# A change to a kernel

A Trainium2 kernel in raw Bass. Each change is traced through the code before it is run; then its result is given, and at the end why.

## The inputs

From the reference program:

~~~python
kernel_name = 'mk_gnn_preln_d4_gnn_r32_9dce5c'
~~~

The reference program's inputs, by name, type and shape:

~~~text
x: float32 [3125, 256]
src: int32 [53125]
dst: int32 [53125]
edge_type_8: int32 [53125]
edge_weight: float32 [53125]
L0_gnn_weight: float32 [256, 256]
L1_gnn_weight: float32 [8, 8192]
L2_gnn_Wq: float32 [256, 256]
L2_gnn_Wk: float32 [256, 256]
L2_gnn_Wv: float32 [256, 256]
L2_gnn_Wo_w: float32 [256, 256]
L2_gnn_Wo_b: float32 [256]
L2_gnn_ln1_g: float32 [256]
L2_gnn_ln1_b: float32 [256]
L2_gnn_ln2_g: float32 [256]
L2_gnn_ln2_b: float32 [256]
L2_gnn_ffn_w1: float32 [256, 512]
L2_gnn_ffn_b1: float32 [512]
L2_gnn_ffn_w2: float32 [512, 256]
L2_gnn_ffn_b2: float32 [256]
L3_gnn_W: float32 [8, 256, 32]
L3_gnn_a: float32 [8, 64]
~~~

## The kernel

This version passes the check below. Parts that the changes do not touch are left out, as marked.

~~~python
from contextlib import ExitStack
import concourse.bass as bass
from concourse import mybir
from concourse.alu_op_type import AluOpType as ALU
ACT = mybir.ActivationFunctionType
AX = mybir.AxisListType
F32 = mybir.dt.float32
I32 = mybir.dt.int32
BF16 = mybir.dt.bfloat16
P = 128
N = 3125
D = 256
# ... lines 13 to 16 left out
NT = N // NP
NTP = NT + 1
EC = -(-E // P)
ET = (E + NT * (P - 1)) // P + 1
G = 5
NG = 4
ITER = ET // (G * NG)
# ... lines 24 to 31 left out
T = G * NG
MW = D + H
assert ET == ITER * G * NG and N == NT * NP
class Link:
    def __init__(self, eng, sem):
        self.eng, self.sem, self.n = eng, sem, 0
    def __call__(self, ins):
        self.n += 1
        ins.then_inc(self.sem, 1)
        self.eng.wait_ge(self.sem, self.n)
def build(nc, x, src, dst, edge_type_8, edge_weight, L0_gnn_weight, L1_gnn_weight, L2_gnn_Wq, L2_gnn_Wk,
# ... lines 43 to 51 left out
    rel_table = dram("rel_table", [NTP * NP * H, D])
    key_table = dram("key_table", [NTP * NP, D])
    value_table = dram("value_table", [NTP * NP, D])
    wh_table = dram("wh_table", [NTP * NP, D])
    s1_table = dram("s1_table", [NTP * NP, H])
    score_rows = dram("score_rows", [SQ * H, P])
    prob_rows = dram("prob_rows", [SQ * H, P])
    with top:
        def sb(ctx, name, shape, dt=F32):
            return ctx.enter_context(nc.sbuf_tensor(name, shape, dt))
# ... lines 62 to 74 left out
        X = sb(top, "X", [NP, NTP, D])
        acc = sb(top, "acc", [NP, NTP, MW])
        table = sb(top, "table", [NP, NTP, D])
        ident = sb(top, "ident", [P, P])
        iota_f = sb(top, "iota_f", [P, P])
        iota_p = sb(top, "iota_p", [P, 1])
        ones = sb(top, "ones", [P, P])
        own_s = sb(top, "own_s", [1, ET], I32)
        own_d = sb(top, "own_d", [1, ET], I32)
        meta = sb(top, "meta", [P, ET, 4])
        rel_idx = sb(top, "rel_idx", [P, ET], I32)
        src_idx = sb(top, "src_idx", [P, ET], I32)
        slot_idx = sb(top, "slot_idx", [P, ET], I32)
        ldst = sb(top, "ldst", [P, ET])
        lsrc = sb(top, "lsrc", [P, ET])
        rstd = sb(top, "rstd", [NP, NTP])
        nmr = sb(top, "nmr", [NP, NTP])
        def constants_and_edges():
            with ExitStack() as c:
                srcn, dstn, typn = (sb(c, n, [P, EC], I32) for n in ("srcn", "dstn", "typn"))
# ... lines 95 to 100 left out
                before = sb(c, "before", [P, P])
# ... lines 102 to 116 left out
                offs = sb(c, "offs", [1, ET], I32)
# ... lines 118 to 120 left out
                (s_set, s_in, s_const, s_ch, s_pe, s_cnt, s_end, s_rows, s_seq, s_x, s_ld, s_off, s_ready, s_tr, s_trc,
                 s_fill, s_ld2) = (sem(c, "e_" + n) for n in
                            "set in const ch pe cnt end rows seq x ld off ready tr trc fill ld2".split())
                q = ET // 4
                tiles = edges.rearrange("e (o f) -> e o f", o=1)
                def load_rows(eng, half, done):
                    with eng.Fori(0, ET // 8) as i:
                        js = [i * 8 + (half * 4 + k) for k in range(4)]
                        at = [eng.value_load(offs[0:1, bass.ds(j, 1)], min_val=0, max_val=E) for j in js]
                        for j, off in zip(js, at):
                            eng.dma_start(meta[:, bass.ds(j, 1), :], tiles[bass.ds(off, P), :, :]).then_inc(done, 16)
                with nc.Block() as block:
# ... lines 133 to 138 left out
                    def _(pool):
# ... lines 140 to 142 left out
                        k(g.iota(iota_f[:, :], [[1, P]], base=0, channel_multiplier=0, **exact))
# ... lines 144 to 147 left out
                        k(g.affine_select(out=before[:, :], in_=ones[:, :], pattern=[[1, P]], compare_op=ALU.is_gt,
                                          fill=0.0, base=0, channel_multiplier=-1))
                        k(g.affine_select(out=upto[:, :], in_=ones[:, :], pattern=[[1, P]], compare_op=ALU.is_ge,
                                          fill=0.0, base=0, channel_multiplier=-1))
                        k(g.affine_select(out=ident[:, :], in_=ident[:, :], pattern=[[1, P]], compare_op=ALU.not_equal,
                                          fill=1.0, base=0, channel_multiplier=-1))
                    @block.sync
                    def _(sp):
# ... lines 156 to 167 left out
                        with sp.Fori(0, ITER) as i:
# ... lines 169 to 183 left out
                        sp.wait_ge(s_seq, 16 * (3 + ITER + 8))
# ... lines 185 to 207 left out
                    def _(dve):
# ... lines 209 to 239 left out
                        with dve.Fori(0, NT) as b:
                            at = b * 6 + n0
                            tile = iota_f[:, bass.ds(b, 1)]
# ... lines 243 to 277 left out
                        with dve.Fori(0, NT) as b:
                            v.tensor_scalar(tmp[:, :], bins[:, :], iota_f[:, bass.ds(b, 1)], first[:, bass.ds(b, 1)],
# ... lines 280 to 318 left out
        def moments(of, tag):
            with ExitStack() as c:
                st = sb(c, tag + "st", [NP, NTP, 6])
                s_st, s_sq, s_ch = (sem(c, tag + n) for n in ("s_st", "s_sq", "s_ch"))
                with nc.Block() as block:
                    @block.vector
                    def _(dve):
                        v = nc.vector
                        with dve.Fori(0, NTP) as t:
                            v.bn_stats(st[:, bass.ds(t, 1), :].rearrange("p t f -> p (t f)"),
                                       of[:, bass.ds(t, 1), 0:D].rearrange("p t f -> p (t f)")).then_inc(s_st, 1)
                        dve.wait_ge(s_st, NTP)
# ... lines 331 to 346 left out
        def project(tag, w, width, units, put, store=None, copies=2, stores=1, rows=None):
            with ExitStack() as c:
# ... lines 349 to 351 left out
                pT = [ps(c, f"{tag}pT{s}", [P, 2, 256]) for s in range(2)]
                pO = [ps(c, f"{tag}pO{s}", [P, banks * 512]) for s in range(2)]
                s_h, s_t, s_c, s_o, s_e, s_d = ([sem(c, f"{tag}{n}{s}") for s in range(2)]
                                                for n in ("s_h", "s_t", "s_c", "s_o", "s_e", "s_d"))
                U, C = units, copies
# ... lines 357 to 366 stand in the diff
                                else:
                                    nc.scalar.activation(h[:, s, :], rows[:, bass.ds(t, 1), 0:D].rearrange("p t f -> p (t f)"),
                                                         ACT.Copy).then_inc(s_h[s], 1)
# ... lines 370 to 393 stand in the diff
                                        for k, rhs in parts:
                                            ins = nc.tensor.matmul(pO[z][0:NP, n0:n1], hT[:, s, k, :], rhs,
                                                                   start=k == parts[0][0], stop=k == parts[-1][0])
# ... lines 397 to 418 stand in the diff
            with ExitStack() as c:
                wt = sb(c, "w0", [P, 2, D])
                load_all([(wt[:, :, :], L0_gnn_weight.rearrange("(k p) n -> p k n", p=P))], "w0")
                moments(X, "a0")
# ... lines 423 to 429 stand in the diff
        def layer1_in():
            with ExitStack() as c:
                wt = sb(c, "w1", [P, 2, H, P])
                ry = sb(c, "ry", [NP, 2, H, 2, P])
                s_z = sem(c, "w1z")
# ... lines 435 to 440 left out
                load_all([(wt[(b % 4) * DH:(b % 4 + 1) * DH, b // 4, :, (b % 4) * DH:(b % 4 + 1) * DH], blocks[b])
                          for b in range(H)], "w1")
                moments(X, "a1")
                def w(u, n0, n1):
                    return [(u, wt[:, u, n0 // P:n1 // P, :])]
# ... lines 446 to 453 stand in the diff
                            nc.scalar.activation(o, i, ACT.Copy).then_inc(s_e[u], 1)
                        else:
                            nc.vector.tensor_copy(o, i).then_inc(s_e[u], 1)
# ... lines 457 to 463 stand in the diff
        def layer2_in():
            with ExitStack() as c:
                wt = sb(c, "w2", [P, 2, 3 * D])
                kv = sb(c, "kv", [NP, 2, 2 * D])
                load_all([(wt[:, :, i * D:(i + 1) * D], a.rearrange("(k p) n -> p k n", p=P))
                          for i, a in enumerate((L2_gnn_Wk, L2_gnn_Wv, L2_gnn_Wq))], "w2")
# ... lines 470 to 485 stand in the diff
                project("d2", whole(wt), 3 * D, 1, put, store, stores=2)
        def layer3_in():
            with ExitStack() as c:
                wt = sb(c, "w3", [P, 2, D + 2 * H])
                av = sb(c, "av", [P, H, 2 * DH])
# ... lines 491 to 501 left out
                            for i in range(2):
                                go(nc.vector.tensor_tensor(wa[:, :, :], wt[:, k, 0:D].rearrange("p (h d) -> p h d", h=H),
                                                           av[:, :, i * DH:(i + 1) * DH], ALU.mult))
                                go(nc.vector.tensor_reduce(wt[:, k, D + i * H:D + (i + 1) * H], wa[:, :, :], AX.X, ALU.add))
                moments(X, "a3")
# ... lines 507 to 520 stand in the diff
                project("d3", whole(wt), D + 2 * H, 1, put, store, stores=2)
        def load_all(pairs, tag):
            with ExitStack() as c:
                s_l = sem(c, tag + "ld")
                with nc.Block() as block:
# ... lines 526 to 530 left out
        def add_sums(tag):
            with ExitStack() as c:
                s_a = sem(c, tag + "a")
                with nc.Block() as block:
                    @block.vector
                    def _(dve):
                        nc.vector.tensor_tensor(X[:, 0:NT, :], X[:, 0:NT, :], acc[:, 0:NT, 0:D], ALU.add).then_inc(s_a, 1)
                        dve.wait_ge(s_a, 1)
                        nc.vector.memset(acc[:, :, :], 0.0).then_inc(s_a, 1)
        regs = {e.engine: [e.alloc_register(f"own_{k}_{i}") for i in range(G)]
                for k, e in (("pe", nc.tensor), ("dve", nc.vector))}
        def owners(eng, own, it, q, hi):
            eng.reg_load(regs[eng.engine], own[0:1, bass.ds(it * T + q * G, G)])
            return [eng.snap(r, min_val=0, max_val=hi) for r in regs[eng.engine]]
        def scatter_by_source():
            with ExitStack() as c:
                bl = sb(c, "bl", [NP, NG, G * P])
                oht = sb(c, "oht", [NP, NG, G * P])
# ... lines 549 to 554 stand in the diff
                    sem(c, "sc_" + n) for n in "oht_made idx_made expanded messaged s_d".split())
                with nc.Block() as block:
                    @block.sync
                    def _(sp):
                        with sp.Fori(0, ITER) as it:
# ... lines 560 to 564 left out
                    def _(dve):
                        v = nc.vector
                        dve.sem_inc(oht_made, NG)
                        with dve.Fori(0, ITER) as it:
                            for q in range(NG):
                                dve.wait_ge(bl_in[q], it * 16 + 16)
# ... lines 571 to 577 stand in the diff
                    @block.tensor
                    def _(pe):
                        pe.sem_inc(expanded, T)
                        with pe.Fori(0, ITER) as it:
                            for q in range(NG):
                                own = owners(pe, own_d, it, q, NT)
                                pe.wait_ge(oht_made, it * NG + (NG + q + 1))
                                for i in range(G):
                                    n = q * G + i
                                    pe.wait_ge(messaged, it * T + (T + n - 1))
                                    nc.tensor.matmul(pE[n % 2][:, 0:D], oht[:, q, i * P:(i + 1) * P],
                                                     table[:, bass.ds(own[i], 1), :], start=True, stop=True
                                                     ).then_inc(expanded, 1)
                    @block.scalar
                    def _(act):
# ... lines 593 to 599 stand in the diff
                                    nc.scalar.activation(msg[:, q, i, 0:D], pE[n % 2][:, 0:D], ACT.Copy,
                                                         scale=meta[:, bass.ds(it * T + n, 1), 2]).then_inc(messaged, 1)
                    @block.gpsimd
                    def _(pool):
# ... lines 604 to 609 stand in the diff
                                pool.wait_ge(messaged, it * T + (T + (q + 1) * G))
                                pool.wait_ge(s_d, it * NG + (q + 2))
                                nc.gpsimd.tensor_tensor(dummy[:, :], dummy[:, :], dummy[:, :], ALU.add).then_inc(s_d, 1)
                                for i in range(G):
                                    nc.gpsimd.indirect_dma_start(
# ... lines 615 to 621 stand in the diff
                msg = sb(c, tag + "msg", [P, NG, G, MW])
                oh = sb(c, tag + "oh", [P, T, NP])
                idx = sb(c, tag + "idx", [P, NG, G], I32)
                prows = sb(c, tag + "prows", [10 * H, 2, P])
                pcols = sb(c, tag + "pcols", [P, T, H])
                dummy = sb(c, tag + "dummy", [1, 1], I32)
                pM = [ps(c, f"{tag}pM{i}", [P, 512]) for i in range(G)]
                pT = [ps(c, f"{tag}pT{i}", [P, 512]) for i in range(2)]
                filled = [sem(c, f"{tag}filled{q}") for q in range(NG)]
                p_in = [sem(c, f"{tag}p_in{k}") for k in range(2)]
                idx_made, oh_made, summed, added, turned, copied, prepared, s_d = (
                    sem(c, tag + n) for n in "idx_made oh_made summed added turned copied prepared s_d".split())
                table_of, index = gather or (None, None)
                fill = 16 * (G if gather else 1)
                with nc.Block() as block:
                    @block.sync
                    def _(sp):
                        if probs or not gather:
# ... lines 640 to 646 stand in the diff
                                    for q in range(NG):
                                        sp.wait_ge(summed, it * T + (q + 1) * G)
                                        sp.dma_start(msg[:, q, :, :], by_src[bass.ds((it * T + q * G) * P, G * P), :]
                                                     .rearrange("(t p) f -> p t f", p=P)).then_inc(filled[q], 16)
                    @block.gpsimd
                    def _(pool):
                        if gather:
                            nc.gpsimd.memset(dummy[:, :], 0).then_inc(s_d, 1)
                            with pool.Fori(0, ITER) as it:
                                for q in range(NG):
                                    pool.wait_ge(idx_made, it * NG + (q + 1))
                                    pool.wait_ge(summed, it * T + (q + 1) * G)
                                    pool.wait_ge(s_d, it * NG + (q + 1))
                                    nc.gpsimd.tensor_tensor(dummy[:, :], dummy[:, :], dummy[:, :], ALU.add).then_inc(s_d, 1)
                                    for i in range(G):
                                        nc.gpsimd.indirect_dma_start(
                                            msg[:, q, i, 0:D], None, table_of,
# ... lines 664 to 687 stand in the diff
                                                        ).then_inc(turned, 1)
                            for q in range(NG):
                                pe.wait_ge(filled[q], it * fill + fill)
                                pe.wait_ge(oh_made, it * NG + (q + 1))
                                for i in range(G):
                                    n = q * G + i
                                    pe.wait_ge(added, it * T + (n + 1))
                                    nc.tensor.matmul(pM[i][0:NP, 0:width], oh[:, n, :], msg[:, q, i, 0:width],
                                                     start=True, stop=True).then_inc(summed, 1)
                    @block.vector
                    def _(dve):
                        v = nc.vector
                        def add(it, q):
                            node_tile = owners(dve, own, it, q, NT)
                            for i in range(G):
                                n = q * G + i
                                dve.wait_ge(summed, it * T + (T + n + 1))
                                dve.wait_ge(added, it * T + (n + G))
# ... lines 706 to 717 stand in the diff
                                    v.tensor_copy(msg[:, q, :, D:MW], pq).then_inc(prepared, 1)
                                    place = ldst[:, at].unsqueeze(2)
                                elif gather:
                                    place = ldst[:, at].unsqueeze(2)
                                else:
                                    dve.wait_ge(filled[q], it * fill + fill)
                                    place = msg[:, q, :, D:D + 1]
                                o = oh[:, q * G:(q + 1) * G, :]
                                if weighted:
                                    for i in range(G):
                                        j = bass.ds(it * T + (q * G + i), 1)
                                        ins = v.tensor_scalar(oh[:, q * G + i, :], iota_f[:, 0:NP], ldst[:, j], meta[:, j, 2],
                                                              ALU.is_equal, ALU.mult)
                                else:
                                    ins = v.tensor_tensor(o, iota_f[:, 0:NP].unsqueeze(1).to_broadcast([P, G, NP]),
# ... lines 733 to 737 left out
        def scores(tag, table_of, width):
            dots = width == D
            with ExitStack() as c:
# ... lines 741 to 744 left out
                idx = sb(c, tag + "idx", [P, NG, G], I32)
                sc = sb(c, tag + "sc", [P, T, H])
                srow = sb(c, tag + "srow", [10 * H, 2, P])
                dummy = sb(c, tag + "dummy", [1, 1], I32)
                pE = [ps(c, f"{tag}pE{s}", [P, 512]) for s in range(4)]
                pT = [ps(c, f"{tag}pT{s}", [P, 512]) for s in range(2)]
                bl_in, gathered = ([sem(c, f"{tag}{n}{q}") for q in range(NG)] for n in ("bl_in", "gathered"))
                stored = [sem(c, f"{tag}stored{k}") for k in range(2)]
                oht_made, idx_made, expanded, scored, multiplied, turned, copied, s_d = (
                    sem(c, tag + n) for n in "oht_made idx_made expanded scored multiplied turned copied s_d".split())
                with nc.Block() as block:
                    @block.sync
                    def _(sp):
                        with sp.Fori(0, ITER) as it:
# ... lines 759 to 763 left out
                    def _(pool):
                        nc.gpsimd.memset(dummy[:, :], 0).then_inc(s_d, 1)
                        with pool.Fori(0, ITER) as it:
                            for q in range(NG):
                                pool.wait_ge(idx_made, it * NG + (q + 1))
                                pool.wait_ge(multiplied, it * T + (q + 1) * G)
                                pool.wait_ge(s_d, it * NG + (q + 1))
                                nc.gpsimd.tensor_tensor(dummy[:, :], dummy[:, :], dummy[:, :], ALU.add).then_inc(s_d, 1)
                                for i in range(G):
                                    nc.gpsimd.indirect_dma_start(
                                        rows[:, q, i, :], None, table_of,
# ... lines 775 to 787 stand in the diff
                            for q in range(NG):
                                own = owners(pe, own_d, it, q, NT)
                                pe.wait_ge(oht_made, it * NG + (NG + q + 1))
                                for i in range(G):
                                    n = q * G + i
                                    pe.wait_ge(multiplied, it * T + (T + n - 3))
                                    nc.tensor.matmul(pE[n % 4][:, 0:width], oht[:, q, i * P:(i + 1) * P],
                                                     table[:, bass.ds(own[i], 1), 0:width], start=True, stop=True
                                                     ).then_inc(expanded, 1)
                                if q == 2:
                                    turn(it, 0)
# ... lines 799 to 823 stand in the diff
                                            AX.X, ALU.add).then_inc(scored, 1)
                        with dve.Fori(0, ITER) as it:
                            for q in range(NG):
                                dve.wait_ge(bl_in[q], it * 16 + 16)
                                dve.wait_ge(expanded, it * T + (q + 1) * G)
                                v.tensor_scalar(oht[:, q, :], bl[:, q, :], iota_p[0:NP, :], None,
# ... lines 830 to 844 stand in the diff
                                            head_sums(it, n - 1)
                                    else:
                                        v.tensor_tensor(sc[:, n, :], rows[:, q, i, :], pE[n % 4][:, 0:width],
                                                        ALU.add).then_inc(multiplied, 1)
                            if dots:
                                head_sums(it, T - 1)
        def softmax(tag, floor_zero, slope, scale):
            with ExitStack() as c:
# ... lines 853 to 860 left out
                s_in, s_pe, s_ch, s_e, s_p, s_out = (sem(c, tag + n) for n in "s_in s_pe s_ch s_e s_p s_out".split())
                by_head = score_rows.rearrange("(c t h) p -> h c t p", c=CH, t=CT, h=H)
                to_head = prob_rows.rearrange("(c t h) p -> h c t p", c=CH, t=CT, h=H)
                with nc.Block() as block:
# ... lines 865 to 878 left out
                    def _(pe):
                        for d in range(2):
                            pe.wait_ge(s_e, 2 * d + 1)
# ... lines 882 to 884 left out
                            pe.wait_ge(s_e, 2 * d + 2)
                            nc.tensor.transpose(pC[:, d:d + 1], row[:, 3, :], ident[0:1, 0:1]).then_inc(s_pe, 1)
                    @block.vector
                    def _(dve):
# ... lines 889 to 896 left out
                        for d in range(2):
# ... lines 898 to 904 left out
                            v.tensor_reduce(ends[:, 2 * d + 1:2 * d + 2], mask[:, :], AX.X, ALU.min).then_inc(s_e, 1)
# ... lines 906 to 916 left out
                            v.memset(row[:, 0, :], 0.0).then_inc(s_e, 1)
# ... lines 918 to 925 left out
                        v.tensor_tensor(s[:, :], s[:, :], m[:, :], ALU.subtract).then_inc(s_e, 1)
                    @block.scalar
                    def _(act):
                        act.wait_ge(s_e, 5)
                        nc.scalar.activation(s[:, :], s[:, :], ACT.Exp).then_inc(s_p, 1)
        def divide(tag, add, least):
            with ExitStack() as c:
                s_ch = sem(c, tag + "ch")
                with nc.Block() as block:
                    @block.vector
                    def _(dve):
# ... lines 937 to 940 left out
                        for h in range(H):
                            a = acc[:, :, h * DH:(h + 1) * DH]
                            v.tensor_tensor(a, a, acc[:, :, D + h:D + h + 1].to_broadcast([NP, NTP, DH]), ALU.mult).then_inc(s_ch, 1)
                        dve.wait_ge(s_ch, 2 + H)
        def normalise(tag, to, of, func, gain=None, shift=None):
            with ExitStack() as c:
                s_n, s_ch = sem(c, tag + "n"), sem(c, tag + "ch")
                with nc.Block() as block:
                    @block.scalar
                    def _(act):
                        with act.Fori(0, NTP) as t:
# ... lines 952 to 954 left out
                    if gain is not None:
                        @block.vector
                        def _(dve):
                            go = Link(dve, s_ch)
                            dve.wait_ge(s_n, NTP)
                            wide = [NP, NTP, D]
                            go(nc.vector.tensor_tensor(to[:, :, :], to[:, :, :], gain[0:NP, :].unsqueeze(1).to_broadcast(wide), ALU.mult))
                            go(nc.vector.tensor_tensor(to[:, :, :], to[:, :, :], shift[0:NP, :].unsqueeze(1).to_broadcast(wide), ALU.add))
        def add_row(tag, to, row):
            with ExitStack() as c:
                s_ch = sem(c, tag + "ch")
                with nc.Block() as block:
                    @block.vector
                    def _(dve):
                        nc.vector.tensor_tensor(to[:, :, :], to[:, :, :], row[0:NP, :].unsqueeze(1).to_broadcast([NP, NTP, D]),
                                                ALU.add).then_inc(s_ch, 1)
                        dve.wait_ge(s_ch, 1)
        def feed_forward(w1, w2, b1):
            F = 4
            with ExitStack() as c:
                uT = sb(c, "uT", [P, 2, 2, NP])
                gT = sb(c, "gT", [P, 2, F, NP])
                u = sb(c, "u", [NP, 2, D])
                pT = [ps(c, f"ffT{s}", [P, 2, 256]) for s in range(2)]
                pH = [ps(c, f"ffH{s}", [P, F, P]) for s in range(2)]
                pO = [ps(c, f"ffO{s}", [P, 512]) for s in range(2)]
                s_u, s_t, s_c, s_h, s_g, s_o, s_a = ([sem(c, f"ff_{n}{s}") for s in range(2)]
                                                     for n in "u t c h g o a".split())
# ... lines 983 to 1031 stand in the diff
            with ExitStack() as c:
                wo = sb(c, "wo", [P, 2, D])
                vecs = sb(c, "vecs", [P, 6, D])
                w1 = sb(c, "w1f", [P, 2, 2 * D])
                w2 = sb(c, "w2f", [P, 4, D])
                b1 = sb(c, "b1f", [P, 4])
# ... lines 1038 to 1041 left out
                         + [(vecs[:, i, :], a.partition_broadcast(P)) for i, a in enumerate(
                             (L2_gnn_Wo_b, L2_gnn_ln1_g, L2_gnn_ln1_b, L2_gnn_ffn_b2, L2_gnn_ln2_g, L2_gnn_ln2_b))], "fw")
                divide("dv2", 1e-8, 0.0)
                normalise("n2", table, X, ACT.Relu)
                add_row("bo", table, vecs[:, 0, :])
# ... lines 1047 to 1053 stand in the diff
                moments(table, "m1")
                normalise("n3", table, table, ACT.Identity, vecs[:, 1, :], vecs[:, 2, :])
                feed_forward(w1, w2, b1)
                add_row("b2", table, vecs[:, 3, :])
                moments(table, "m2")
                normalise("n4", table, table, ACT.Identity, vecs[:, 4, :], vecs[:, 5, :])
                s_a = sem(c, "resid")
                with nc.Block() as block:
                    @block.vector
                    def _(dve):
                        nc.vector.tensor_tensor(X[:, :, :], X[:, :, :], table[:, :, :], ALU.add).then_inc(s_a, 1)
                        nc.vector.memset(acc[:, :, :], 0.0).then_inc(s_a, 1)
        def write_out():
            with ExitStack() as c:
                s_o = sem(c, "written")
                with nc.Block() as block:
                    @block.sync
                    def _(sp):
                        sp.dma_start(out.rearrange("(t p) f -> p t f", p=NP), X[:, 0:NT, :]).then_inc(s_o, 16)
                        sp.wait_ge(s_o, 16)
# ... lines 1074 to 1102 left out
~~~

## The check

Each version is built for the chip and then run in the instruction-level simulator with its race detector on. The run must end, and the outputs must be finite and agree with the reference within bounds. A version can fail by a data race, a semaphore race, a deadlock, NaN or inf, wrong values, a read of memory that it has not written, or a refusal by the build. The simulator fills memory that was never written with NaN and refuses most reads of bytes that still belong to an earlier tile. The race detector takes semaphore waits and drains, with what follows from them, as order. Queue order serves between TensorE's matmuls and transposes, except in the row-tile case below; on another engine it does not order a compute instruction's write after an earlier compute instruction's read, whatever the distance. It also counts as data races, when nothing orders them, two engines on one PSUM bank and 32-partition quadrant, reads included; two matmuls from different row tiles of one tiling mode into one bank and quadrant; and two Pool instructions in which different Q7 cores both read or both write the same 16 partitions, the cores being counted from each operand's start partition. A wait on an engine's compute instruction covers its earlier compute instructions. Most reads of SBUF or PSUM bytes last written under another tensor's name are refused, padding included.

## Change 1, to the kernel above

~~~diff
--- before.py
+++ after.py
@@ -357,10 +357,12 @@
                 with nc.Block() as block:
                     @block.scalar
                     def _(act):
+                        for s in range(2):
+                            act.sem_inc(s_e[s], 1)
                         with act.Fori(0, NTP // 2) as it:
                             for s in range(2):
                                 t = it * 2 + s
-                                act.wait_ge(s_t[s], it)
+                                act.wait_ge(s_t[s], it + 1)
                                 if rows is None:
                                     nc.scalar.activation(h[:, s, :], X[:, bass.ds(t, 1), :].rearrange("p t f -> p (t f)"), ACT.Relu,
                                                          bias=nmr[:, bass.ds(t, 1)], scale=rstd[:, bass.ds(t, 1)]).then_inc(s_h[s], 1)
@@ -370,24 +372,27 @@
                             put("act", act, it, pO, s_o, s_e, s_d)
                     @block.tensor
                     def _(pe):
+                        for s in range(2):
+                            pe.sem_inc(s_t[s], 1)
+                            pe.sem_inc(s_o[s], 1)
                         with pe.Fori(0, NTP // 2) as it:
                             for s in range(2):
                                 pe.wait_ge(s_h[s], it + 1)
-                                pe.wait_ge(s_c[s], it)
+                                pe.wait_ge(s_c[s], it + 1)
                                 for k in range(2):
                                     ins = nc.tensor.transpose(pT[s][:, k, 0:NP], h[:, s, k * P:(k + 1) * P], ident[0:NP, 0:NP])
                                 ins.then_inc(s_t[s], 1)
                             for s in range(2):
-                                pe.wait_ge(s_c[s], it + 1)
+                                pe.wait_ge(s_c[s], it + 2)
                                 for u in range(U):
                                     z = (s * U + u) % 2
                                     if U == 2:
                                         if s == 0:
-                                            pe.wait_ge(s_e[z], it * 2)
+                                            pe.wait_ge(s_e[z], it * 2 + 1)
                                         else:
-                                            pe.wait_ge(s_e[z], it * 2 + 1)
+                                            pe.wait_ge(s_e[z], it * 2 + 2)
                                     else:
-                                        pe.wait_ge(s_e[z], it * C)
+                                        pe.wait_ge(s_e[z], it * C + 1)
                                     for n0 in range(0, width, 512):
                                         n1 = min(width, n0 + 512)
                                         parts = w(u, n0, n1)
@@ -397,22 +402,26 @@
                                     ins.then_inc(s_o[z], 1)
                     @block.vector
                     def _(dve):
+                        for s in range(2):
+                            dve.sem_inc(s_c[s], 1)
                         with dve.Fori(0, NTP // 2) as it:
                             for s in range(2):
-                                dve.wait_ge(s_t[s], it + 1)
+                                dve.wait_ge(s_t[s], it + 2)
                                 if U == 2:
-                                    dve.wait_ge(s_o[1], it * 2)
+                                    dve.wait_ge(s_o[1], it * 2 + 1)
                                 else:
-                                    dve.wait_ge(s_o[s], it)
+                                    dve.wait_ge(s_o[s], it + 1)
                                 nc.vector.tensor_copy(hT[:, s, :, :], pT[s][:, :, 0:NP]).then_inc(s_c[s], 1)
                             put("dve", dve, it, pO, s_o, s_e, s_d)
                     if store is not None:
                         @block.sync
                         def _(sp):
+                            for s in range(2):
+                                sp.sem_inc(s_d[s], 1)
                             with sp.Fori(0, NTP // 2) as it:
                                 store(sp, it, s_e, s_d)
                             for s in range(2):
-                                sp.wait_ge(s_d[s], stores * 16 * (NTP // 2))
+                                sp.wait_ge(s_d[s], stores * 16 * (NTP // 2) + 1)
         def whole(wt):
             return lambda u, n0, n1: [(k, wt[:, k, n0:n1]) for k in range(2)]
         def layer0_in():
@@ -423,7 +432,7 @@
                 def put(who, eng, it, pO, s_o, s_e, s_d):
                     if who == "act":
                         for s in range(2):
-                            eng.wait_ge(s_o[s], it + 1)
+                            eng.wait_ge(s_o[s], it + 2)
                             nc.scalar.activation(table[:, bass.ds(it * 2 + s, 1), :].rearrange("p t f -> p (t f)"),
                                                  pO[s][0:NP, 0:D], ACT.Copy).then_inc(s_e[s], 1)
                 project("d0", whole(wt), D, 1, put, copies=1)
@@ -446,8 +455,8 @@
                 def put(who, eng, it, pO, s_o, s_e, s_d):
                     u = 0 if who == "act" else 1
                     for s in range(2):
-                        eng.wait_ge(s_o[u], it * 2 + (s + 1))
-                        eng.wait_ge(s_d[s], it * 16)
+                        eng.wait_ge(s_o[u], it * 2 + (s + 2))
+                        eng.wait_ge(s_d[s], it * 16 + 1)
                         o = ry[:, s, :, u, :]
                         i = pO[u][0:NP, :].rearrange("p (r f) -> p r f", r=H)
                         if u == 0:
@@ -457,7 +466,7 @@
                 def store(sp, it, s_e, s_d):
                     for s in range(2):
                         for u in range(2):
-                            sp.wait_ge(s_e[u], it * 2 + (s + 1))
+                            sp.wait_ge(s_e[u], it * 2 + (s + 2))
                         sp.dma_start(rel_table[bass.ds((it * 2 + s) * (NP * H), NP * H), :].rearrange("(p r) f -> p (r f)", r=H),
                                      ry[:, s, :, :, :].rearrange("p r k f -> p (r k f)")).then_inc(s_d[s], 16)
                 project("d1", w, H * P, 2, put, store)
@@ -470,16 +479,16 @@
                 moments(X, "a2")
                 def put(who, eng, it, pO, s_o, s_e, s_d):
                     for s in range(2):
-                        eng.wait_ge(s_o[s], it + 1)
+                        eng.wait_ge(s_o[s], it + 2)
                         if who == "act":
-                            eng.wait_ge(s_d[s], it * 32)
+                            eng.wait_ge(s_d[s], it * 32 + 1)
                             nc.scalar.activation(kv[:, s, :], pO[s][0:NP, 0:2 * D], ACT.Copy).then_inc(s_e[s], 1)
                         else:
                             nc.vector.tensor_copy(table[:, bass.ds(it * 2 + s, 1), :].rearrange("p t f -> p (t f)"),
                                                   pO[s][0:NP, 2 * D:3 * D]).then_inc(s_e[s], 1)
                 def store(sp, it, s_e, s_d):
                     for s in range(2):
-                        sp.wait_ge(s_e[s], it * 2 + 2)
+                        sp.wait_ge(s_e[s], it * 2 + 3)
                         rows = bass.ds((it * 2 + s) * NP, NP)
                         sp.dma_start(key_table[rows, :], kv[:, s, 0:D]).then_inc(s_d[s], 16)
                         sp.dma_start(value_table[rows, :], kv[:, s, D:2 * D]).then_inc(s_d[s], 16)
@@ -507,14 +516,14 @@
                 def put(who, eng, it, pO, s_o, s_e, s_d):
                     if who == "act":
                         for s in range(2):
-                            eng.wait_ge(s_o[s], it + 1)
-                            eng.wait_ge(s_d[s], it * 32)
+                            eng.wait_ge(s_o[s], it + 2)
+                            eng.wait_ge(s_d[s], it * 32 + 1)
                             nc.scalar.activation(wh[:, s, :], pO[s][0:NP, 0:MW], ACT.Copy).then_inc(s_e[s], 1)
                             nc.scalar.activation(table[:, bass.ds(it * 2 + s, 1), 0:H].rearrange("p t f -> p (t f)"),
                                                  pO[s][0:NP, MW:MW + H], ACT.Copy).then_inc(s_e[s], 1)
                 def store(sp, it, s_e, s_d):
                     for s in range(2):
-                        sp.wait_ge(s_e[s], it * 2 + 2)
+                        sp.wait_ge(s_e[s], it * 2 + 3)
                         rows = bass.ds((it * 2 + s) * NP, NP)
                         sp.dma_start(wh_table[rows, :], wh[:, s, 0:D]).then_inc(s_d[s], 16)
                         sp.dma_start(s1_table[rows, :], wh[:, s, D:MW]).then_inc(s_d[s], 16)
@@ -549,6 +558,7 @@
                 msg = sb(c, "msg", [P, NG, G, MW])
                 idx = sb(c, "idx", [P, NG, G], I32)
                 dummy = sb(c, "sc_dummy", [1, 1], I32)
+                counted = sb(c, "sc_counted", [1, NG])
                 pE = [ps(c, f"pE{s}", [P, 512]) for s in range(2)]
                 bl_in, scattered = ([sem(c, f"sc_{n}{q}") for q in range(NG)] for n in ("bl_in", "scattered"))
                 oht_made, idx_made, expanded, messaged, s_d = (
@@ -571,7 +581,7 @@
                                 dve.wait_ge(expanded, it * T + (q + 1) * G)
                                 v.tensor_scalar(oht[:, q, :], bl[:, q, :], iota_p[0:NP, :], None,
                                                 ALU.is_equal).then_inc(oht_made, 1)
-                                dve.wait_ge(scattered[q], it * (16 * G))
+                                dve.wait_ge(scattered[q], it * (16 * G) + 16)
                                 j = bass.ds((it * NG + q) * G, G)
                                 v.tensor_copy(msg[:, q, :, D:D + 1], lsrc[:, j].unsqueeze(2)).then_inc(idx_made, 1)
                                 v.tensor_copy(idx[:, q, :], slot_idx[:, j]).then_inc(idx_made, 1)
@@ -593,7 +603,7 @@
                         act.sem_inc(messaged, T)
                         with act.Fori(0, ITER) as it:
                             for q in range(NG):
-                                act.wait_ge(scattered[q], it * (16 * G))
+                                act.wait_ge(scattered[q], it * (16 * G) + 16)
                                 for i in range(G):
                                     n = q * G + i
                                     act.wait_ge(expanded, it * T + (T + n + 1))
@@ -604,6 +614,8 @@
                         nc.gpsimd.memset(dummy[:, :], 0).then_inc(s_d, 1)
                         nc.gpsimd.memset(msg[:, :, :, D + 1:MW], 0.0).then_inc(s_d, 1)
                         pool.wait_ge(s_d, 2)
+                        for q in range(NG):
+                            nc.gpsimd.dma_start(counted[:, q:q + 1], iota_f[0:1, q:q + 1]).then_inc(scattered[q], 16)
                         with pool.Fori(0, ITER) as it:
                             for q in range(NG):
                                 pool.wait_ge(idx_made, it * (2 * NG) + 2 * (q + 1))
@@ -615,7 +627,7 @@
                                         by_src, bass.IndirectOffsetOnAxis(ap=idx[:, q, i:i + 1], axis=0), msg[:, q, i, :], None,
                                         bounds_check=ET * P - 1, oob_is_err=False).then_inc(scattered[q], 16)
                         for q in range(NG):
-                            pool.wait_ge(scattered[q], ITER * 16 * G)
+                            pool.wait_ge(scattered[q], ITER * 16 * G + 16)
         def sum_over_edges(tag, own, gather=None, weighted=False, probs=False):
             width = MW if probs else D
             with ExitStack() as c:
@@ -640,7 +652,7 @@
                             with sp.Fori(0, ITER) as it:
                                 if probs:
                                     for k in range(2):
-                                        sp.wait_ge(turned, it * 2)
+                                        sp.wait_ge(turned, it * 2 + 1)
                                         sp.dma_start(prows[:, k, :], prob_rows[bass.ds((it * T + k * 10) * H, 10 * H), :]
                                                      ).then_inc(p_in[k], 16)
                                 if not gather:
@@ -664,24 +676,26 @@
                                             bass.IndirectOffsetOnAxis(ap=idx[:, q, i:i + 1], axis=0)).then_inc(filled[q], 16)
                     @block.scalar
                     def _(act):
+                        act.sem_inc(copied, 1)
                         if gather:
                             with act.Fori(0, ITER) as it:
                                 for q in range(NG):
-                                    act.wait_ge(filled[q], it * fill)
+                                    act.wait_ge(summed, it * T + (q + 1) * G)
                                     nc.scalar.activation(idx[:, q, :], index[:, bass.ds((it * NG + q) * G, G)],
                                                          ACT.Copy).then_inc(idx_made, 1)
                                 if probs:
                                     for k in range(2):
-                                        act.wait_ge(turned, it * 2 + (k + 1))
-                                        act.wait_ge(prepared, it * NG)
+                                        act.wait_ge(turned, it * 2 + (k + 2))
+                                        act.wait_ge(prepared, it * NG + 1)
                                         nc.scalar.activation(pcols[:, k * 10:(k + 1) * 10, :].rearrange("p t h -> p (t h)"),
                                                              pT[k][:, 0:10 * H], ACT.Copy).then_inc(copied, 1)
                     @block.tensor
                     def _(pe):
+                        pe.sem_inc(turned, 1)
                         pe.sem_inc(summed, T)
                         with pe.Fori(0, ITER) as it:
                             if probs:
-                                pe.wait_ge(copied, it * 2)
+                                pe.wait_ge(copied, it * 2 + 1)
                                 for k in range(2):
                                     pe.wait_ge(p_in[k], it * 16 + 16)
                                     nc.tensor.transpose(pT[k][:, 0:10 * H], prows[:, k, :], ident[0:10 * H, 0:10 * H]
@@ -706,12 +720,13 @@
                                 at = acc[:, bass.ds(node_tile[i], 1), 0:width]
                                 v.tensor_tensor(at, at, pM[i][0:NP, 0:width].unsqueeze(1), ALU.add).then_inc(added, 1)
                         dve.sem_inc(added, G)
+                        dve.sem_inc(prepared, 1)
                         with dve.Fori(0, ITER) as it:
                             for q in range(NG):
                                 at = bass.ds((it * NG + q) * G, G)
                                 if probs:
                                     dve.wait_ge(filled[q], it * fill + fill)
-                                    dve.wait_ge(copied, it * 2 + (q // 2 + 1))
+                                    dve.wait_ge(copied, it * 2 + (q // 2 + 2))
                                     m = msg[:, q, :, 0:D].rearrange("p g (h d) -> p g h d", h=H)
                                     pq = pcols[:, q * G:(q + 1) * G, :]
                                     v.tensor_tensor(m, m, pq.unsqueeze(3).to_broadcast([P, G, H, DH]), ALU.mult)
@@ -775,13 +790,14 @@
                                         bass.IndirectOffsetOnAxis(ap=idx[:, q, i:i + 1], axis=0)).then_inc(gathered[q], 16)
                     @block.tensor
                     def _(pe):
+                        pe.sem_inc(turned, 1)
                         pe.sem_inc(expanded, T)
                         def turn(it, k):
                             if dots:
-                                pe.wait_ge(scored, it * T + (k + 1) * 10)
+                                pe.wait_ge(scored, it * T + (k * 10 + 11))
                             else:
                                 pe.wait_ge(multiplied, it * T + (T + (k + 1) * 10))
-                            pe.wait_ge(copied, it * 2 + k)
+                            pe.wait_ge(copied, it * 2 + (k + 1))
                             nc.tensor.transpose(pT[k][0:10 * H, 0:P], sc[:, k * 10:(k + 1) * 10, :].rearrange("p t h -> p (t h)"),
                                                 ident[:, :]).then_inc(turned, 1)
                         with pe.Fori(0, ITER) as it:
@@ -799,25 +815,29 @@
                             turn(it, 1)
                     @block.scalar
                     def _(act):
+                        act.sem_inc(copied, 1)
+                        for k in range(2):
+                            act.sem_inc(stored[k], 1)
                         with act.Fori(0, ITER) as it:
                             for q in range(NG):
-                                act.wait_ge(gathered[q], it * (16 * G))
+                                act.wait_ge(multiplied, it * T + (q + 1) * G)
                                 nc.scalar.activation(idx[:, q, :], src_idx[:, bass.ds((it * NG + q) * G, G)],
                                                      ACT.Copy).then_inc(idx_made, 1)
                             for k in range(2):
-                                act.wait_ge(turned, it * 2 + (k + 1))
-                                act.wait_ge(stored[k], it * 16)
+                                act.wait_ge(turned, it * 2 + (k + 2))
+                                act.wait_ge(stored[k], it * 16 + 1)
                                 nc.scalar.activation(srow[:, k, :], pT[k][0:10 * H, 0:P], ACT.Copy).then_inc(copied, 1)
-                                act.wait_ge(copied, it * 2 + (k + 1))
+                                act.wait_ge(copied, it * 2 + (k + 2))
                                 act.dma_start(score_rows[bass.ds((it * T + k * 10) * H, 10 * H), :], srow[:, k, :]
                                               ).then_inc(stored[k], 16)
                         for k in range(2):
-                            act.wait_ge(stored[k], ITER * 16)
+                            act.wait_ge(stored[k], ITER * 16 + 1)
                     @block.vector
                     def _(dve):
                         v = nc.vector
                         dve.sem_inc(oht_made, NG)
                         dve.sem_inc(multiplied, T)
+                        dve.sem_inc(scored, 1)
                         def head_sums(it, n):
                             dve.wait_ge(multiplied, it * T + (T + n + 1))
                             v.tensor_reduce(sc[:, n, :], prod[:, n % 2, :].rearrange("p (h d) -> p h d", h=H),
@@ -830,15 +850,15 @@
                                                 ALU.is_equal).then_inc(oht_made, 1)
                                 dve.wait_ge(gathered[q], it * (16 * G) + 16 * G)
                                 if q == 0:
-                                    dve.wait_ge(turned, it * 2)
+                                    dve.wait_ge(turned, it * 2 + 1)
                                 for i in range(G):
                                     n = q * G + i
                                     dve.wait_ge(expanded, it * T + (T + n + 1))
                                     if dots:
                                         if n:
-                                            dve.wait_ge(scored, it * T + (n - 1))
+                                            dve.wait_ge(scored, it * T + n)
                                         else:
-                                            dve.wait_ge(scored, it * T)
+                                            dve.wait_ge(scored, it * T + 1)
                                         v.tensor_tensor(prod[:, n % 2, :], rows[:, q, i, :], pE[n % 4][:, 0:width],
                                                         ALU.mult).then_inc(multiplied, 1)
                                         if n:
@@ -983,49 +1003,57 @@
                 with nc.Block() as block:
                     @block.tensor
                     def _(pe):
+                        for s in range(2):
+                            for counted in (s_t[s], s_h[s], s_o[s]):
+                                pe.sem_inc(counted, 1)
                         with pe.Fori(0, NTP // 2) as it:
                             for s in range(2):
                                 pe.wait_ge(s_u[s], it + 1)
-                                pe.wait_ge(s_c[s], it)
+                                pe.wait_ge(s_c[s], it + 1)
                                 for k in range(2):
                                     ins = nc.tensor.transpose(pT[s][:, k, 0:NP], u[:, s, k * P:(k + 1) * P], ident[0:NP, 0:NP])
                                 ins.then_inc(s_t[s], 1)
                             for s in range(2):
-                                pe.wait_ge(s_c[s], it + 1)
-                                pe.wait_ge(s_g[s], it * F)
+                                pe.wait_ge(s_c[s], it + 2)
+                                pe.wait_ge(s_g[s], it * F + 1)
                                 for f in range(F):
                                     for k in range(2):
                                         ins = nc.tensor.matmul(pH[s][:, f, 0:NP], w1[:, k, f * P:(f + 1) * P], uT[:, s, k, :],
                                                                start=k == 0, stop=k == 1)
                                 ins.then_inc(s_h[s], 1)
                             for s in range(2):
-                                pe.wait_ge(s_g[s], it * F + F)
-                                pe.wait_ge(s_a[s], it)
+                                pe.wait_ge(s_g[s], it * F + (F + 1))
+                                pe.wait_ge(s_a[s], it + 1)
                                 for f in range(F):
                                     ins = nc.tensor.matmul(pO[s][0:NP, 0:D], gT[:, s, f, :], w2[:, f, :], start=f == 0, stop=f == F - 1)
                                 ins.then_inc(s_o[s], 1)
                     @block.scalar
                     def _(act):
+                        for s in range(2):
+                            act.sem_inc(s_g[s], 1)
                         with act.Fori(0, NTP // 2) as it:
                             for s in range(2):
-                                act.wait_ge(s_t[s], it)
+                                act.wait_ge(s_t[s], it + 1)
                                 nc.scalar.activation(u[:, s, :], table[:, bass.ds(it * 2 + s, 1), :].rearrange("p t f -> p (t f)"),
                                                      ACT.Copy).then_inc(s_u[s], 1)
                             for s in range(2):
-                                act.wait_ge(s_h[s], it + 1)
-                                act.wait_ge(s_o[s], it)
+                                act.wait_ge(s_h[s], it + 2)
+                                act.wait_ge(s_o[s], it + 1)
                                 for f in range(F):
                                     nc.scalar.activation(gT[:, s, f, :], pH[s][:, f, 0:NP], ACT.Gelu,
                                                          bias=b1[:, f:f + 1]).then_inc(s_g[s], 1)
                     @block.vector
                     def _(dve):
+                        for s in range(2):
+                            dve.sem_inc(s_c[s], 1)
+                            dve.sem_inc(s_a[s], 1)
                         with dve.Fori(0, NTP // 2) as it:
                             for s in range(2):
-                                dve.wait_ge(s_t[s], it + 1)
-                                dve.wait_ge(s_h[s], it)
+                                dve.wait_ge(s_t[s], it + 2)
+                                dve.wait_ge(s_h[s], it + 1)
                                 nc.vector.tensor_copy(uT[:, s, :, :], pT[s][:, :, 0:NP]).then_inc(s_c[s], 1)
                             for s in range(2):
-                                dve.wait_ge(s_o[s], it + 1)
+                                dve.wait_ge(s_o[s], it + 2)
                                 at = table[:, bass.ds(it * 2 + s, 1), :]
                                 nc.vector.tensor_tensor(at, at, pO[s][0:NP, 0:D].unsqueeze(1), ALU.add).then_inc(s_a[s], 1)
         def transformer_rest():
@@ -1047,7 +1075,7 @@
                 def put(who, eng, it, pO, s_o, s_e, s_d):
                     if who == "dve":
                         for s in range(2):
-                            eng.wait_ge(s_o[s], it + 1)
+                            eng.wait_ge(s_o[s], it + 2)
                             at = table[:, bass.ds(it * 2 + s, 1), :]
                             nc.vector.tensor_tensor(at, at, pO[s][0:NP, 0:D].unsqueeze(1), ALU.add).then_inc(s_e[s], 1)
                 project("dO", whole(wo), D, 1, put, copies=1, rows=acc)
~~~

### Trace

**Step 1. Hunks in order.**
- `project`: presets of 1 on `s_e` (scalar), `s_t` and `s_o` (tensor), `s_c` (vector) and `s_d` (sync); their waits rise by 1. `s_h` is untouched.
- `put`/`store` of layers 0 to 3: waits on `s_o`, `s_d`, `s_e` rise by 1.
- `scatter_by_source`: new `counted` [1, NG]; four Pool DMAs add 16 to `scattered[q]`; its waits rise by 16.
- `sum_over_edges`: presets on `copied`, `turned`, `prepared`; the `filled` wait before `idx` becomes a `summed` wait.
- `scores`: presets on `turned`, `copied`, `stored`, `scored`; the `gathered` wait before `idx` becomes a `multiplied` wait.
- `feed_forward`: presets on all its pairs except `s_u`.
- Last `put` (`dO`): `s_o` wait rises by 1.

**Step 2. `project`, U = 1.** Take s = 0, it = 0. Scalar passes `s_t >= 1` on the preset and writes `h`. Tensor passes `s_h >= 1` and `s_c >= 1` and transposes, so `s_t` = 2. Vector passes `s_t >= 2` and `s_o >= 1` and copies `hT`, so `s_c` = 2. Tensor passes `s_c >= 2` and `s_e >= 1`, the matmuls run, and `s_o` = 2. `put` waits `s_o >= it + 2` = 2.
At it = 12 (NTP = 26, so 13 trips) `s_t` stands at 13 before the transpose and scalar wants 13; afterwards it is 14 and vector wants 14. With C = 2, `s_e` is 1 + 24 = 25 and tensor wants 12·2 + 1 = 25. With `copies=1` it is 13 against 13. The counts fit.

**Step 3. `project`, U = 2 (layer 1).** Here z = u. Tensor at s = 0 wants `s_e[z] >= it * 2 + 1`: 1 on the first trip, 25 on the last, which is the preset plus all earlier evacuations. At s = 1 it wants one more, the s = 0 evacuation. `put` wants `s_o[u] >= it * 2 + (s + 2)`: 2 then 3 on trip 0, as the two matmul groups raise it from 1. Vector's `s_o[1] >= it * 2 + 1` covers both groups of the earlier trip. `store` wants `s_e[u]` at 2 and 3, and both are reached.

**Step 4. Can two engines' increments meet one wait?** `s_e[1]` in layer 1 is preset by scalar and raised by vector. Could vector's increment satisfy `pe.wait_ge(s_e[1], 1)`? Vector's copy waits `s_o[1] >= 2`, which needs a matmul that tensor issues after that very wait, so only the preset meets it. The same chain holds for `dO` (vector evacuates) and for layer 2 (both engines evacuate): each evacuation waits `s_o[s] >= it + 2`.

**Step 5. `s_d` mixes a 1 with DMA 16s.** The DMA guidance in the Trainium skill asks for a dedicated semaphore at zero on first DMA use, with waits at multiples of 16, because partial counts do not tell what landed. Can a partial count pass here? In layers 2 and 3, trip 0 wants 1, and no DMA has been issued before `s_e` reaches 3, which follows that wait. Trip 1 wants 33 = 1 + 32, the full count of both stores, and the next pair is issued only after that wait releases a new evacuation. Layer 1 wants 17 = 1 + 16. In layers 2 and 3 the last wait is 2·16·13 + 1 = 417, the full sum. No partial count reaches a threshold. Whether a nonzero start itself would be refused does not follow from the printed code; it stays as residual risk.

**Step 6. `scatter_by_source`.** `counted[:, q:q + 1]` is written by four DMAs at separate elements, from `iota_f` row 0, which was filled by an earlier block. SBUF to SBUF from Pool is legal, and nothing reads `counted`.
Could the counting DMA and the scatters both be in flight on `scattered[q]`? Vector waits `scattered[q] >= 16` before its two `idx_made` increments, and Pool waits `idx_made` before the scatters, so the counting DMA has landed. Trip 1 wants 96 = 16 + 80, all five scatters. The end wants ITER·80 + 16, which also closes `counted` before release. Scalar's wait has the same value before writing `msg`. Pool queues the four DMAs before its loop and waits on nothing vector holds, so there is no cycle.

**Step 7. `sum_over_edges`, the removed `filled` wait.** `idx[:, q, :]` is read by the previous trip's gathers. Does `summed >= it * T + (q + 1) * G` prove those are over? T = 20 is preset. At it = 1, q = 0 it wants 25, which is five matmuls of trip 0; tensor issued them after `pe.wait_ge(filled[q], it * fill + fill)`, the whole 80. The order follows transitively. At it = 0 it wants 5 to 20, all met by the preset.
Is there a new cycle? Scalar's trip-1 `pcols` copy now stands behind `summed` = 40, all trip-0 matmuls. The last of those wants `added >= 20`, the preset 5 plus 15 adds, so through q = 2 of trip 0. These need only trip-0 work by scalar, which is finished. The calls of `add` are among the omitted lines, but Pool already held the same `summed` wait before each gather.

**Step 8. The probs counters.** `turned` is 1, 2, 3 over trip 0; scalar wants 2 and 3, and sync wants 1 then 3. `copied` runs 1, 2, 3; vector wants 2 for q = 0, 1 and 3 for q = 2, 3; tensor wants 1 then 3. `prepared` is 1 then 5 and scalar wants 1 then 5. Each is raised only by its presetting engine.

**Step 9. `scores`.** At it = 1, q = 0, `multiplied >= 25` means five products of trip 0, made after vector's full `gathered[q]` wait. So `idx` is free to be rewritten.
`scored`: before product n, head sums through n − 2 are issued, giving 1 + (n − 1) = n; the code wants `it * T + n`. At n = 0 it wants `it * T + 1`, all earlier trips. `turn` wants 11 after ten sums and 21 after twenty. Tensor reaches `turn(it, 0)` after q = 2, so the expansion of n = 10 that `head_sums(it, 9)` follows has been issued.
`copied` is wanted at 1 and 2 by `turn`, and at 2 and 3 before each row DMA. `stored[k]` is 1, then 17, with one DMA in flight per semaphore; the end wants ITER·16 + 1.

**Step 10. `feed_forward`.** `s_g` starts at 1, gains 4 a trip, and is wanted at 4it + 1 and 4it + 5. `s_h` and `s_o` are wanted at it + 1 by the overwriter and it + 2 by the reader. `s_a`, `s_c` and `s_t` fit the same way; `s_u` has no preset and keeps it + 1. The loop name `counted` there hides no buffer in that scope.

**Step 11. Weighing.** Every shifted threshold equals preset plus old count, and the two replaced waits are stronger through tensor's and vector's own waits. The riskiest new access is the `idx` rewrite in `sum_over_edges`, closed by `pe.wait_ge(filled[q], it * fill + fill)` ahead of the matmuls that raise `summed`. What remains is the nonzero start of `s_d` and `stored`. A pass is expected.

Verdict before the run: it passes the check (chance of passing: 87 in 100).

### Result

The version passed the check.

## Why change 1 passed

A near version failed with a data race:

~~~text
RaceCondition: Single-core race (core 0)
WRITE(sc_dummy) without proper synchronization with prior op READ(sc_dummy) that updates sc_scattered1 to 16, but this WRITE only waited on sc_scattered1 >= 0 since its last clear or decrement (15 increments before that are not counted). The prior op is SDMA packets on SWDGE queue 0 (qPoolDynamic) engines 0 (#1 on engine 0).
Prior Instruction I-1594 :  PL DMACopy out=[dt.int32@sc_counted_set+1:[[4, 1], [1, 1]]] in=[dt.int32@sc_dummy_set:[[1, 1], [1, 1]]] queue=qPoolDynamic mode=Copy oob_is_err=True cce_op=AluOpType.bypass single_packet=False ant_dge_precooked=False  update:S[sc_scattered1]+=16
[cut]
~~~

From that version to this one:

~~~diff
--- before.py
+++ after.py
@@ -559,5 +559,5 @@
                 idx = sb(c, "idx", [P, NG, G], I32)
                 dummy = sb(c, "sc_dummy", [1, 1], I32)
-                counted = sb(c, "sc_counted", [1, NG], I32)
+                counted = sb(c, "sc_counted", [1, NG])
                 pE = [ps(c, f"pE{s}", [P, 512]) for s in range(2)]
                 bl_in, scattered = ([sem(c, f"sc_{n}{q}") for q in range(NG)] for n in ("bl_in", "scattered"))
@@ -616,5 +616,5 @@
                         pool.wait_ge(s_d, 2)
                         for q in range(NG):
-                            nc.gpsimd.dma_start(counted[:, q:q + 1], dummy[:, :]).then_inc(scattered[q], 16)
+                            nc.gpsimd.dma_start(counted[:, q:q + 1], iota_f[0:1, q:q + 1]).then_inc(scattered[q], 16)
                         with pool.Fori(0, ITER) as it:
                             for q in range(NG):
~~~

The weak place is the four counting DMAs in `scatter_by_source`. A DMA reads its source after it is issued, and Pool goes straight into its loop. At trip 0, q = 0, Pool has waited `idx_made` >= 2. Vector gives that only after `dve.wait_ge(scattered[q], it * (16 * G) + 16)` for q = 0. So only the first counting DMA is known to be finished; those for q = 1, 2 and 3 may still be reading.

In the near version they read `dummy[:, :]`, and Pool's loop rewrites it with `nc.gpsimd.tensor_tensor(dummy[:, :], dummy[:, :], dummy[:, :], ALU.add)`. The message names that pair: a write of `sc_dummy` against the DMA read that raises `sc_scattered1`, with only `>= 0` waited for. The q = 0 write is likely the one meant.

Here the source is `iota_f[0:1, q:q + 1]`, filled in an earlier block; the printed lines of this block never write it, so there is nothing to race with. `counted` becomes F32 to match.

The destination elements are separate and unread, and `pool.wait_ge(scattered[q], ITER * 16 * G + 16)` covers each DMA before release. The deciding rule, that issuing a DMA first does not order its read before a later compute write, while a wait on its completion does, comes from the message and agrees with the Trainium skill's page on DMA.

The trace in hindsight. The forecast was right. Step 6 decided it: it noted that `iota_f` was "filled by an earlier block" and that vector's wait for 16 precedes the scatters of the same q. It did not ask whether Pool rewrites the DMAs' source while the later three are in flight, which is where the near version failed. The figures in steps 2, 3 and 5 built on "NTP = 26" rest on a left-out definition of `NP`; the relations hold for any even count. The pass settles the doubt of steps 5 and 11 about nonzero starts of `s_d` and `stored` for this check only; a chip was not run.

To carry over. When a DMA is added only to count a semaphore up, check what later writes its source: a wait on the first such DMA's semaphore does not cover those issued after it, so the source should be something that nothing rewrites while they are in flight.
